# A change to a kernel

A Trainium2 kernel in raw Bass. Each change is traced through the code before it is run; then its result is given, and at the end why.

## The kernel

This version passes the check below. Parts that the changes do not touch are left out, as marked.

~~~python
from contextlib import ExitStack
import concourse.bass as bass
import numpy as np
from concourse import mybir
F32 = mybir.dt.float32
F32R = mybir.dt.float32r
U32 = mybir.dt.uint32
ALU = mybir.AluOpType
ACT = mybir.ActivationFunctionType
AX = mybir.AxisListType
ds = bass.ds
P = 128
B, S, D = 8, 512, 256
KT = D // P
TT = S // P
T = B * S
EPS_LN = 1e-5
BIG = 1e30
KVH = 16
HD = 64
def hold(ctx, nc, spent=None, side=None):
    def sb(name, shape, dt=F32):
        return ctx.enter_context(nc.sbuf_tensor(name, shape, dt, side=side))
    def ps(name, shape=(P, 512)):
        return ctx.enter_context(nc.psum_tensor(name, list(shape), F32))
    def sem(name):
        held = ctx.enter_context(nc.semaphore(name))
        if spent is not None:
            spent.append(held)
        return held
    return sb, ps, sem
# ... lines 32 to 38 left out
SLOTS = 3
NF = 1 + TOP
LEAD = 6
def layernorm_phase(nc, x_dram, ident, xh, xl, xsum, acc, w_gate, b_gate, alpha, row_sb, coef_sb, spent):
    XR = 3
    with ExitStack() as ctx:
        sb, ps, sem = hold(ctx, nc, spent)
# ... lines 46 to 57 left out
        at = sb("gt_at", [B, 8], U32)
# ... lines 59 to 71 left out
        cleared = sem("ln_cleared")
# ... lines 73 to 75 left out
        loaded = sem("gt_loaded")
# ... lines 77 to 82 left out
        def _(sp):
            for n in range(B):
# ... lines 85 to 87 left out
                if n == XR - 1:
                    sp.dma_start(wg[:], w_gate.rearrange("(k p) e -> p k e", p=P)).then_inc(loaded, 16)
                    sp.dma_start(bg[:], b_gate.rearrange("(a e) -> a e", a=1).broadcast_to([B, E0])).then_inc(loaded, 16)
                    sp.dma_start(al[:], alpha.broadcast_to([B, 1])).then_inc(loaded, 16)
            sp.wait_ge(loaded, 48)
# ... lines 93 to 95 left out
        def _(pool):
            pool.memset(ident[:], 0.0).then_inc(id_done, 1)
            pool.wait_ge(id_done, 1)
            pool.affine_select(out=ident[:], in_=ident[:], compare_op=ALU.not_equal, fill=1.0, base=0,
                               pattern=[[-1, P]], channel_multiplier=1).then_inc(id_done, 1)
            for n in range(B):
# ... lines 102 to 105 left out
                pool.memset(acc[:, :, n * S:n * S + S], 0.0).then_inc(cleared, 1)
            pool.wait_ge(cleared, B)
        @block.vector
        def _(dve):
            dve.memset(eps[:], EPS_LN).then_inc(eps_done, 1)
            def spread(n):
# ... lines 112 to 194 left out
        def _(pe):
# ... lines 196 to 205 left out
            pe.wait_ge(loaded, 48)
# ... lines 207 to 210 left out
def network_phase(nc, x_dram, w1_all, w2_all, b1_all, b2_all, ident, rows, coef, w1_early, w2_early, early_loaded,
                  xh_dram, xl_dram, acc, x1_dram, spent):
    R = B * NF
    with ExitStack() as ctx:
        sb, ps, sem = hold(ctx, nc)
# ... lines 216 to 222 left out
        hidden = sb("nw_h", [P, SLOTS, S])
# ... lines 224 to 258 left out
        def _(sp):
# ... lines 260 to 273 left out
            def load_x(b, par):
                at = b * S
                for to, src in ((xh[par], xh_dram), (xl[par], xl_dram)):
                    sp.dma_start(to[:].bitcast(F32), src[:, :, ds(at, S)]).then_inc(x_loaded[par], 16)
# ... lines 278 to 501 left out
def head_attention_phase(nc, w_heads, wo_heads, slopes, ident, xh, xl, acc, xh_dram, xl_dram, row_sb, coef_sb,
                         rows_dram, coef_dram, rows, coef, w1_all, w2_all, w1_early, w2_early, early_loaded, spent):
    with ExitStack() as ctx:
        sb, ps, sem = hold(ctx, nc, spent)
# ... lines 506 to 517 left out
        pT = [sb(f"at_pT{i}", [P, 2, TT, S]) for i in range(2)]
# ... lines 519 to 533 left out
        consts = sem("at_consts")
# ... lines 535 to 578 left out
        def _(sp):
# ... lines 580 to 600 left out
            with sp.Fori(0, KVH // 2) as jj:
                for jp in range(2):
# ... lines 603 to 606 left out
                    to, half = ((xh_dram, xh), (xl_dram, xl))[jp]
                    sp.dma_start(to[:, :, ds(jj * S, S)], half[:, :, ds(jj * S, S)].bitcast(F32)).then_inc(spilled, 16)
# ... lines 609 to 620 left out
        def _(pool):
            pool.iota(rel[:], [[-1, S]], base=S - P, channel_multiplier=1,
                      allow_small_or_imprecise_dtypes=True).then_inc(consts, 1)
            pool.wait_ge(consts, 1)
            pool.affine_select(out=rel[:], in_=rel[:], compare_op=ALU.is_ge, fill=BIG, base=S - P,
                               pattern=[[-1, S]], channel_multiplier=1).then_inc(consts, 1)
# ... lines 627 to 716 left out
        def _(dve):
# ... lines 718 to 722 left out
            dve.memset(pT[1][:], 0.0).then_inc(zeroed, 1)
            dve.wait_ge(slope_loaded, 16)
            dve.wait_ge(consts, 2)
# ... lines 726 to 744 left out
            def mask(n, u):
                N = (block_of(u // 2) + 1) * P
                wait_alone(dve, scored, n * 8 + (6 if 2 <= u < 6 else u + 1), dve_ticks)
                dve.tensor_tensor_reduce(out=p_sb[:, u, 0:N], in0=s_ps[u % 2][:, score_at(u // 2)],
                                         in1=bias[:, u % 2, S - N:S], scale=1.0, scalar=BIG, op0=ALU.add,
# ... lines 750 to 753 left out
            def turn_out(n, j, par):
                qt = block_of(j)
                dve.wait_ge(turned, n * TT + (3 if j == 1 else j + 1))
                dve.tensor_copy(pT[par][:, :, 0:qt + 1, qt * P:qt * P + HD], turned_half(0)[:, :, turned_at(j), :])\
# ... lines 758 to 810 left out
        def _(pe):
# ... lines 812 to 824 left out
            def turn_v(n, par):
                for i in range(TT):
                    ins = pe.transpose(m_ps[2][:, HD * i:HD * i + HD], vT[HD:P, P * i:P * i + P], ident[HD:P, HD:P])
# ... lines 828 to 844 left out
            def score(n, par, j, late=None):
                u, qt = 2 * j, block_of(j)
                at = slice(qt * P, qt * P + P)
# ... lines 848 to 850 left out
                for i, (q, k) in enumerate([(0, 0), (1, 0), (0, 1)]):
                    if i == 2 and late is not None:
                        late()
                    for h in range(2):
                        rows = slice(HD * h, HD * h + HD)
# ... lines 856 to 859 left out
            def turn(j):
                qt = block_of(j)
                for h in range(2):
                    for k in range(qt + 1):
                        for half in range(2):
                            rows = slice(HD * half, HD * half + HD)
                            ins = pe.transpose(turned_half(half)[:, h, turned_at(j).start + k, :],
                                               p_sb[rows, 2 * j + h, k * P:k * P + P], ident[rows, rows])
                ins.then_inc(turned, 1)
            def weigh(n, par, last=None):
                for k in range(TT):
                    if k == TT - 1 and last is not None:
                        last()
                    for h in range(2):
                        ins = pe.matmul(o_ps[HD * h:HD * h + HD, k * P:S], v[par][:, k, :],
                                        pT[par][:, h, k, k * P:S], start=(k == 0), stop=(k == TT - 1))
# ... lines 876 to 929 left out
            project_out(0, lambda: pe.wait_ge(o_low, KVH * B + 1), lambda: None, lambda: None)
RH = D // HD
# ... lines 932 to 938 stand in the diff
        stats = sb("rc_stats", [P, TT, 6])
        mv = sb("rc_mv", [P, TT, 2])
# ... lines 941 to 949 left out
        ahead = sb("rc_ahead", [P, S])
        factor = sb("rc_factor", [P, RH, S])
        yT = [sb(f"rc_yT{i}", [P, KT, S + 1]) for i in range(2)]
        v = [sb(f"rc_v{i}", [P, TT, D]) for i in range(2)]
# ... lines 954 to 959 stand in the diff
        x_loaded = [sem("rc_x_loaded0"), sem("rc_x_loaded1")]
        w_loaded = sem("rc_w_loaded")
# ... lines 962 to 965 left out
        cleared = sem("rc_cleared")
# ... lines 967 to 979 left out
        decayed = sem("rc_decayed")
        read = sem("rc_read")
# ... lines 982 to 987 stand in the diff
        def row(vector):
            return vector.rearrange("(a h) -> a h", a=1).broadcast_to([P, RH])
# ... lines 990 to 992 left out
        def _(sp):
            sp.dma_start(gam[:], row(decay)).then_inc(w_loaded, 16)
            sp.dma_start(la[:], row(log_alpha)).then_inc(w_loaded, 16)
            for i in range(2):
# ... lines 997 to 1002 stand in the diff
            for n in range(B):
                if n + 2 < B:
                    sp.wait_ge(normed, TT * (n + 1))
# ... lines 1006 to 1013 stand in the diff
                sp.wait_ge(s_stored[i], 16 * (B // 2))
        @block.gpsimd
        def _(pool):
            pool.iota(ahead[:], [[1, S]], base=-1, channel_multiplier=-1,
                      allow_small_or_imprecise_dtypes=True).then_inc(pool_chain, 1)
            for h in range(RH):
# ... lines 1020 to 1025 stand in the diff
                act.wait_ge(var_done, n * TT + TT)
                act.activation(std[:, 0, :], mv[:, :, 1], ACT.Sqrt, bias=eps[:, 0:1]).then_inc(std_done, 1)
            def rms(n):
# ... lines 1029 to 1051 left out
            for h in range(RH):
                act.activation(factor[:, h, :], ahead[:], ACT.Exp, scale=gam[:, h:h + 1], bias=la[:, h:h + 1])\
                    .then_inc(act_chain, 1)
            act.wait_ge(cleared, 1)
# ... lines 1056 to 1075 left out
        def _(dve):
# ... lines 1077 to 1091 left out
            def invert_rms(n):
                dve.wait_ge(rms_done, n + 1)
                dve.reciprocal(r1[:, n * TT:n * TT + TT], std[:, 1, :]).then_inc(r1_done, 1)
# ... lines 1095 to 1110 left out
            ins.then_inc(cleared, 1)
            dve.wait_ge(pool_chain, 1)
            dve.tensor_scalar(ahead[:], ahead[:], 0.0, None, ALU.max).then_inc(dve_chain, 1)
# ... lines 1114 to 1147 left out
        def _(pe):
            def turn(n, k):
# ... lines 1150 to 1154 left out
                for i in range(TT):
                    ins = pe.transpose(n_ps[k][:, P * i:P * i + P], y[:, n * TT + i, P * k:P * k + P], ident[:])
# ... lines 1157 to 1165 left out
            def dots(n, g, t):
# ... lines 1167 to 1169 left out
                for h in range(2):
                    rows = slice(HD * h, HD * h + HD)
# ... lines 1172 to 1233 left out
QH = 16
QD = D // QH
KV1 = 4
REP = QH // KV1
VP = 32
STEPS1 = KV1 * REP
# ... lines 1240 to 1242 left out
M_ROW = 3 * QD
PROJ = {"q0": 0, "q1": P, "kk": 2 * P, "v": 3 * P}
PROJ_COLS = 3 * P + KV1 * QD
QUARTER = P // 4
def q_features():
    m, block, half, h, r = np.ix_(range(2), range(2), range(2), range(4), range(QD // 2))
    return (m * P + block * 64 + h * QD + half * (QD // 2) + r).reshape(-1)
def rope_tables():
    inv = (1.0 / 10000.0 ** (np.arange(0, QD, 2, dtype=np.float32) / np.float32(QD))).astype(np.float32)
# ... lines 1252 to 1254 left out
    sin[:QD // 2] *= -1.0
    d = q_features()[0:P] % QD
    cos_q, sin_q = cos[d], sin[d]
    cos, sin = np.tile(cos, (P // QD, 1)), np.tile(sin, (P // QD, 1))
    k_table = np.concatenate([cos[:P // 2], sin[:P // 2]])
    return np.ascontiguousarray(np.stack([-0.25 * cos_q, -0.25 * sin_q, k_table], 1).astype(np.float32))
def spread_tables():
    table = np.zeros((P, 2, 4, P), np.float32)
    for n in range(4):
        for r in range(P):
            e, c, d = r // 64, r % 64 // QD, r % QD
            if c < 3:
                first = 64 * ((n // 2 + c // 2) % 2)
# ... lines 1268 to 1293 stand in the diff
        shares = sb("aa_shares", [P, S])
        oT = sb("aa_oT", [P, 2, S])
        nmax = sb("aa_nmax", [P, 2, TT, REP])
# ... lines 1297 to 1314 stand in the diff
        act_out = sem("aa_act_out")
        exchanged = [sem(f"aa_exchanged{m}") for m in range(2)]
        q_turned = sem("aa_q_turned")
# ... lines 1318 to 1331 left out
        shares_in = sem("aa_shares_in")
        normed = sem("aa_normed")
        acc_stored = sem("aa_acc_stored")
# ... lines 1335 to 1341 stand in the diff
        SAME = {(1, 0): "M1", (5, 0): "M2", (9, 0): "M3"}
        BEFORE = {(7, 0): "out0", (8, 0): "out1"}
        def side_job(n, s, slot):
# ... lines 1345 to 1352 left out
        ORDER = [(0, name) for name in FIRST]
# ... lines 1354 to 1358 left out
        BY_ACT = [name[0] in "Mkpqx" and name != "kk" for _, name in ORDER]
# ... lines 1360 to 1363 left out
        def out_by(i):
            return BY_ACT[0:i + 1].count(BY_ACT[i])
        def group_of(n, s):
# ... lines 1367 to 1383 stand in the diff
                    to, of = QUARTER * block, QUARTER * (block ^ 1)
                    sp.dma_start(turn2[to:to + QUARTER, m, :], turn1[of:of + QUARTER, m, :]).then_inc(exchanged[m], 16)
            def place(G):
                n, g = divmod(G, KV1)
                sp.wait_ge(act_out, out_by(PLACE[n, f"M{g}"]))
                for h in range(REP):
                    at = 64 * (h % 2) + M_ROW
                    sp.dma_start(q_all[n % 2][at:at + 2, 2 * g + h // 2, :].bitcast(F32),
                                 minusT[2 * h:2 * h + 2, :]).then_inc(placed, 16)
            def pack(G):
                pair, low = G // 2, 64 * (G % 2)
                sp.wait_ge(o_out, G + 1)
                sp.dma_start(totals[:], o_sb[QD:P:VP, :].rearrange("h (j c) -> h j c", c=QD)).then_inc(totals_in, 16)
                if pair >= 2:
                    sp.wait_ge(normed, pair - 1)
                for h in range(REP):
                    at = low + QD * h
                    sp.dma_start(o_packed[pair % 2][at:at + QD, :], o_sb[VP * h:VP * h + QD, :]).then_inc(packed, 16)
            def spread_out(G):
                pair, low = G // 2, 64 * (G % 2)
                sp.wait_ge(inverted, G + 1)
                sp.dma_start(recip_dram[G % 2].rearrange("h (j c) -> (h j) c", c=QD), recip[:]).then_inc(recip_out, 16)
# ... lines 1406 to 1408 left out
                sp.dma_start(shares[low:low + 64, :], recip_dram[G % 2].rearrange("(h a) c -> h a c", a=1)
                             .broadcast_to([REP, QD, S])).then_inc(shares_in, 16)
# ... lines 1411 to 1416 left out
            for G in range(GROUPS):
                if G + 2 < GROUPS:
                    place(G + 2)
                n, g = divmod(G + 1, KV1)
# ... lines 1421 to 1425 left out
                spread_out(G)
                if G % KV1 == KV1 - 1 and G > KV1:
                    b = G // KV1 - 1
# ... lines 1429 to 1459 stand in the diff
                pool.tensor_tensor(turn1[low, 2, :], turn1[low, 2, :], turn2[low, 2, :], ALU.add).then_inc(k_turned, 1)
                pool.wait_ge(k_turned, 2 * n + 1)
                pool.tensor_scalar(kk[low, :], turn1[low, 2, :], 1.0, 1.0, ALU.mult, ALU.mult).then_inc(k_turned, 1)
                pool.wait_ge(k_turned, 2 * n + 2)
            def turn_q(n, m):
                count = 14 * n + 7 * m
                low, high = slice(0, P // 2), slice(P // 2, P)
                pool.wait_ge(exchanged[m], 64 * (n + 1))
                pool.tensor_tensor(turn1[:, m, :], turn1[:, m, :], rope[:, 0, :], ALU.mult).then_inc(q_turned, 1)
                pool.tensor_tensor(turn2[:, m, :], turn2[:, m, :], rope[:, 1, :], ALU.mult).then_inc(q_turned, 1)
                pool.wait_ge(q_turned, count + 2)
                pool.tensor_tensor(turn1[:, m, :], turn1[:, m, :], turn2[:, m, :], ALU.add).then_inc(q_turned, 1)
                pool.wait_ge(q_turned, count + 3)
                pool.tensor_scalar(q_parts[low, m, 0, :], turn1[low, m, :], 1.0, 1.0, ALU.mult, ALU.mult).then_inc(q_turned, 1)
                pool.tensor_scalar(q_parts[high, m, 1, :], turn1[high, m, :], 1.0, 1.0, ALU.mult, ALU.mult).then_inc(q_turned, 1)
                pool.wait_ge(q_turned, count + 5)
                pool.tensor_tensor(q_parts[high, m, 0, :], turn1[low, m, :], q_parts[low, m, 0, :].bitcast(F32), ALU.subtract)\
                    .then_inc(q_turned, 1)
                pool.wait_ge(q_turned, count + 6)
                pool.tensor_tensor(q_parts[low, m, 1, :], turn1[high, m, :], q_parts[high, m, 1, :].bitcast(F32), ALU.subtract)\
# ... lines 1480 to 1489 left out
        def _(act):
            def exps(n, s, piece):
# ... lines 1492 to 1496 left out
                act.activation(pT[group_of(n, s) % 2][:, s % REP, piece * S:piece * S + N], b_ps[done % 3][:, 0:N], ACT.Exp, scale=-1.0)\
                    .then_inc(exped, 1)
            def take_k(n, g):
                act.wait_ge(made, made_by(n, f"k{g}"))
                for e in range(2):
                    row = slice(64 * e, 64 * e + M_ROW)
                    ins = act.activation(k_all[n % 2][row, e, g, :], bank_of(n, f"k{g}")[row, :], ACT.Copy)
# ... lines 1504 to 1507 left out
            def take_x(n, k):
                act.wait_ge(made, made_by(n, f"x{k}"))
                act.activation(xrT[:, k, :], bank_of(n, f"x{k}")[:], ACT.Copy, scale=g1_sb[:, k:k + 1]).then_inc(act_out, 1)
            def take_raw(n, m):
                act.wait_ge(made, made_by(n, f"q{m}"))
                act.activation(turn1[:, m, :], bank_of(n, f"q{m}")[:], ACT.Copy).then_inc(act_out, 1)
            def take_minus(n, g):
                act.wait_ge(made, made_by(n, f"M{g}"))
                if n * KV1 + g > 0:
                    act.wait_ge(placed, 16 * REP * (n * KV1 + g))
# ... lines 1518 to 1524 left out
            def take(job):
# ... lines 1526 to 1529 left out
                if job and job[1][0] == "M":
                    take_minus(job[0], int(job[1][1]))
                if job and job[1][0] == "k" and job[1] != "kk":
# ... lines 1533 to 1539 stand in the diff
            for n in range(B):
                for s in range(STEPS1):
                    G = group_of(n, s)
                    exps(n, s, 0)
                    take(late)
# ... lines 1545 to 1547 left out
                    late = side_job(n, s, 1)
# ... lines 1549 to 1552 left out
        def _(dve):
            low, high = slice(0, P // 2), slice(P // 2, P)
            def make_xr(n, i):
                if n > 0:
                    dve.wait_ge(q_turned, 14 * (n - 1) + 7 * (i // 2) + 7)
                dve.tensor_scalar(xr[:, i, :], y[:, n * TT + i, :], r1[:, n * TT + i:n * TT + i + 1], None, ALU.mult)\
                    .then_inc(xr_made, 1)
            def take_k(n):
                dve.wait_ge(made, made_by(n, "kk"))
                bank = bank_of(n, "kk")
                dve.tensor_tensor(turn1[low, 2, :], bank[low, :], rope[low, 2, :], ALU.mult)
                dve.tensor_tensor(turn2[low, 2, :], bank[high, :], rope[high, 2, :], ALU.mult).then_inc(dve_out, 1)
            def take_v(n):
                dve.wait_ge(made, made_by(n, "v"))
                dve.tensor_copy(v[n % 2][:, :, :, 0:QD], bank_of(n, "v")[:, 0:TT * KV1 * QD]
                                .rearrange("p (i g d) -> p i g d", g=KV1, d=QD)).then_inc(dve_out, 1)
            def low_k(n):
                dve.wait_ge(k_turned, 2 * n + 2)
                dve.tensor_tensor(kk[high, :], turn1[low, 2, :], kk[low, :].bitcast(F32), ALU.subtract).then_inc(k_low, 1)
# ... lines 1572 to 1575 left out
            def mask(G, h, i):
# ... lines 1577 to 1579 left out
                dve.tensor_tensor_reduce(out=a_ps[i % 2][:, 0:N], in0=a_ps[i % 2][:, 0:N], in1=hidden[:, S - N:S], scale=1.0,
                                         scalar=BIG, op0=ALU.add, op1=ALU.min, accum_out=nmax[:, G % 2, i, h:h + 1])\
                    .then_inc(masked, 1)
            def part(G):
                dve.wait_ge(masked, (G + 1) * REP * TT)
                if G > 0:
                    dve.wait_ge(made, made_by((G - 1) // KV1, f"M{(G - 1) % KV1}"))
# ... lines 1587 to 1602 left out
            def take(job):
# ... lines 1604 to 1606 left out
                if name == "kk":
                    take_k(n)
                if name == "v":
                    take_v(n)
                if name[0:3] == "out":
# ... lines 1612 to 1627 stand in the diff
                if h == 0:
                    take((0, "v"))
            part(0)
# ... lines 1631 to 1662 left out
        def _(pe):
# ... lines 1664 to 1667 left out
            def turn_x(n, k):
                pe.wait_ge(xr_made, n * TT + TT)
                bank_free(n, f"x{k}")
                for i in range(TT):
# ... lines 1672 to 1678 stand in the diff
                    ins = pe.matmul(bank_of(n, name)[:], wp[:, k, PROJ[name]:PROJ[name] + P], xrT[:, k, :],
                                    start=(k == 0), stop=(k == KT - 1))
                ins.then_inc(made, 1)
            def project_v(n):
                bank_free(n, "v")
                W = KV1 * QD
                for i in range(TT):
                    for k in range(KT):
                        ins = pe.matmul(bank_of(n, "v")[:, i * W:i * W + W], xrT[:, k, i * P:i * P + P],
                                        wp[:, k, PROJ["v"]:PROJ["v"] + W], start=(k == 0), stop=(k == KT - 1))
                ins.then_inc(made, 1)
            def spread_k(n, g):
                bank_free(n, f"k{g}")
                pe.wait_ge(k_low, n + 1)
                pe.matmul(bank_of(n, f"k{g}")[:], spread[:, 1, g, :], kk[:], start=True, stop=True).then_inc(made, 1)
            def spread_q(n, i):
# ... lines 1695 to 1697 left out
                pe.matmul(bank_of(n, f"p{i}")[:], spread[:, 0, pair_of, :], q_parts[:, m, pair_of // 2, :], start=True, stop=True)\
                    .then_inc(made, 1)
            def turn_minus(n, g):
                bank_free(n, f"M{g}")
                pe.wait_ge(parted, 2 * (n * KV1 + g) + 2)
                for i in range(TT):
                    ins = pe.transpose(bank_of(n, f"M{g}")[0:2 * REP, i * P:i * P + P],
                                       minus[:, i].rearrange("p h c -> p (h c)").bitcast(F32), ident[:])
                ins.then_inc(made, 1)
            def project_out(n, half):
                pe.wait_ge(normed, 2 * n + 2)
                bank_free(n, f"out{half}")
                for i in range(2):
                    at = (2 * half + i) * P
                    for pair in range(2):
                        ins = pe.matmul(bank_of(n, f"out{half}")[:, i * D:i * D + D], oT[:, pair, at:at + P], wo[:, pair, :],
                                        start=(pair == 0), stop=(pair == 1))
                ins.then_inc(made, 1)
            def score(G, h, i):
                n, g = divmod(G, KV1)
# ... lines 1718 to 1726 left out
                pe.matmul(a_ps[i % 2][:, 0:N], q_all[n % 2][:, head // 2, N - P:N], k_all[n % 2][:, head % 2, g, 0:N],
                          start=True, stop=True).then_inc(scored, 1)
            def piece(n, s, part):
                G, h = group_of(n, s), s % REP
                g, par = G % KV1, n % 2
# ... lines 1732 to 1738 left out
                for k, at in blocks:
                    pe.matmul(b_ps[done % 3][:, at:at + S - k * P], k_all[par][:, head % 2, g, k * P:k * P + P],
                              q_all[par][:, head // 2, k * P:S], start=(k < 3), stop=False)
                N = len(blocks) * P
                pe.matmul(b_ps[done % 3][:, 0:N], late[:], twice[:].rearrange("p a q -> p (a q)")[:, 0:N],
                          start=False, stop=True).then_inc(pieced, 1)
            def weigh(G, k):
                n, g = divmod(G, KV1)
# ... lines 1747 to 1750 left out
                for h in range(REP):
                    ins = pe.matmul(o_ps[VP * h:VP * h + VP, k * P:S], v[n % 2][:, k, g, :],
                                    pT[G % 2][:, h, BLOCK_AT[k]:BLOCK_AT[k] + S - k * P], start=(k == 0), stop=(k == TT - 1))
                if k == TT - 1:
                    ins.then_inc(weighed, 1)
            def side(job):
# ... lines 1757 to 1761 left out
                if name == "kk" or name[0] == "q":
# ... lines 1763 to 1765 left out
                if name[0] == "k" and name != "kk":
# ... lines 1767 to 1769 left out
                if name[0] == "M":
                    turn_minus(n, int(name[1]))
                if name[0:3] == "out":
# ... lines 1773 to 1786 stand in the diff
                for name in (("v",), ("q1",), ("k1",), ("p2", "p3", "M0"))[h]:
                    side((0, name))
            for h in range(REP):
                for i in range(TT):
# ... lines 1791 to 1797 stand in the diff
                    ahead = G + 2 < GROUPS
                    piece(n, s, 0)
                    if ahead:
# ... lines 1801 to 1803 left out
                    if ahead:
# ... lines 1805 to 1811 left out
                    if ahead:
# ... lines 1813 to 1816 left out
                    if ahead:
# ... lines 1818 to 1831 left out
TILES = (CH * T + E1 * (XS - 1)) // XS
STEPS_E = T // XS
LANES = TILES * XB
SPARE = S
# ... lines 1836 to 1843 left out
def route_tables():
    table = np.zeros((P, TABLE_COLS), np.float32)
# ... lines 1846 to 1856 left out
        at = W13 + c * KT * H1
# ... lines 1858 to 1863 left out
        at = t * XB + i
        pool.indirect_dma_start(xg[:, i, :], None, rows_dram, bass.IndirectOffsetOnAxis(places[:, at:at + 1], 0))\
            .then_inc(got, 16)
def routing_phase(nc, g2, gate, tables, ident, y, w1, w3, w2, w_all, owner, places, shares, xg, got, rows_dram, acc_dram):
    PARTS = 4
    PER = CH * NT // PARTS
    with ExitStack() as ctx:
        sb, ps, sem = hold(ctx, nc)
# ... lines 1872 to 1875 left out
        sb, _, _ = hold(ctx, nc, side="right")
# ... lines 1877 to 1890 left out
        late = sb("rt_late", [1, TILES, E1 - 1])
# ... lines 1892 to 1905 left out
        loaded = sem("rt_loaded")
# ... lines 1907 to 1934 left out
        block = ctx.enter_context(nc.Block())
        rows_view = rows_dram[0:T].rearrange("(n p) d -> p n d", p=P)
        acc_view = acc_dram[0:T].rearrange("(n p) d -> p n d", p=P)
        @block.sync
        def _(sp):
            sp.dma_start(g2_sb[:], g2).then_inc(loaded, 16)
            sp.dma_start(gate_sb[:], gate.rearrange("(k p) e -> p k e", p=P)).then_inc(loaded, 16)
            sp.dma_start(table[:], tables).then_inc(loaded, 16)
            last = slice((B - 1) * TT, NT)
# ... lines 1944 to 1947 left out
            for to in (rows_dram, acc_dram):
                sp.dma_start(to[T:T + SPARE].rearrange("(n p) d -> p n d", p=P), blank[:]).then_inc(others_stored, 16)
# ... lines 1950 to 1958 left out
            sp.wait_ge(loaded, 48)
# ... lines 1960 to 1962 left out
        def _(pool):
            pool.memset(blank[:], 0.0).then_inc(blanked, 1)
            pool.wait_ge(loaded, 48)
# ... lines 1966 to 2019 left out
        def _(dve):
            dve.memset(eps[:], EPS_RMS).then_inc(chain, 1)
            dve.memset(ends[:], 0.0)
            dve.wait_ge(loaded, 48)
# ... lines 2024 to 2174 left out
def expert_phase(nc, g2, w_all, w_at, ident, owner, places, shares, xg, got, rows_dram, acc_dram, x1_dram, s_dram, out_dram):
    with ExitStack() as ctx:
        sb, ps, sem = hold(ctx, nc, side="right")
# ... lines 2178 to 2222 left out
        def _(sp):
            sp.dma_start(g2_sb[:], g2).then_inc(g2_loaded, 16)
            for e in range(2):
                sp.wait_ge(unit_done, (e + 1) * STEPS_E * 2)
                for b in range(e * B // 2, (e + 1) * B // 2):
                    for to, at in zip(sides(b), (s_view[b], x_view[b])):
                        sp.dma_start(to, at).then_inc(side_loaded[b], 16)
# ... lines 2230 to 2239 left out
        def _(pool):
            for t in range(TILES):
# ... lines 2242 to 2244 left out
                for i in range(XB):
                    at = t * XB + i
                    pool.indirect_dma_start(acc_dram, bass.IndirectOffsetOnAxis(places[:, at:at + 1], 0), o_sb[t % 2][:],
# ... lines 2248 to 2320 left out
        def _(pe):
# ... lines 2322 to 2324 left out
            def turn_x(t):
# ... lines 2326 to 2328 left out
                for k in range(KT):
                    ins = pe.transpose(x_ps[:, XS * k:XS * k + XS], xg[t % XRING][:, 0, P * k:P * k + P], ident[:])
# ... lines 2331 to 2345 left out
            def turn_hidden(U):
# ... lines 2347 to 2350 left out
                for m in range(M2):
                    ins = pe.transpose(t_ps[half][:, P * m:P * m + P], hid[:, half, P * m:P * m + P], ident[:])
# ... lines 2353 to 2382 left out
def recurrent_kernel(nc, x, w_heads, wo_heads, slopes, w_gate, b_gate, alpha, w1_all, w2_all, b1_all, b2_all, w_write,
                     w_read, decay, log_alpha, w_proj, w_out, g1, ropes, spreads, g2, gate1, routes, w1, w3, w2, out):
    xh_dram = nc.dram_tensor("xh_dram", [P, KT, T], F32).ap()
    xl_dram = nc.dram_tensor("xl_dram", [P, KT, T], F32).ap()
    recip_dram = nc.dram_tensor("recip_dram", [2, REP, S], F32).ap()
    rows_dram = nc.dram_tensor("rows_dram", [B, NF], U32).ap()
    coef_dram = nc.dram_tensor("coef_dram", [B, NF], F32).ap()
    x1_dram = nc.dram_tensor("x1_dram", [B, S, D], F32).ap()
    s_dram = nc.dram_tensor("s_dram", [B, S, D], F32).ap()
    yr_dram = nc.dram_tensor("yr_dram", [T + SPARE, D], F32).ap()
    moe_dram = nc.dram_tensor("moe_dram", [T + SPARE, D], F32).ap()
    with ExitStack() as whole:
        sb, _, _ = hold(whole, nc)
        ident = sb("ident", [P, P])
        spent = []
        with ExitStack() as layer0:
            sb, _, _ = hold(layer0, nc)
# ... lines 2400 to 2407 left out
            early_loaded = layer0.enter_context(nc.semaphore("nw_early_loaded"))
            with ExitStack() as mixer:
                sb, _, _ = hold(mixer, nc)
                xh = sb("xh", [P, KT, T], F32R)
                xl = sb("xl", [P, KT, T], F32R)
                layernorm_phase(nc, x, ident, xh, xl, xsum, acc, w_gate, b_gate, alpha, row_sb, coef_sb, spent)
                head_attention_phase(nc, w_heads, wo_heads, slopes, ident, xh, xl, acc, xh_dram, xl_dram, row_sb, coef_sb,
                                     rows_dram, coef_dram, rows, coef, w1_all, w2_all, w1_early, w2_early, early_loaded, spent)
            network_phase(nc, x, w1_all, w2_all, b1_all, b2_all, ident, rows, coef, w1_early, w2_early, early_loaded,
                          xh_dram, xl_dram, acc, x1_dram, spent)
        with ExitStack() as layer1:
            sb, _, _ = hold(layer1, nc)
# ... lines 2420 to 2427 stand in the diff
                owner = sb("owner", [1, TILES], U32)
                places = sb("places", [P, LANES], U32)
                shares = sb("shares", [P, LANES])
                xg = [sb(f"xg{i}", [P, XB, D]) for i in range(XRING)]
                got = [sem(f"rows_got{i}") for i in range(XRING)]
                routing_phase(nc, g2, gate1, routes, ident, y, w1, w3, w2, w_all, owner, places, shares, xg, got, yr_dram,
                              moe_dram)
                expert_phase(nc, g2, w_all, w_at, ident, owner, places, shares, xg, got, yr_dram, moe_dram, x1_dram, s_dram, out)
def lay_out(inputs):
# ... lines 2437 to 2441 left out
    def halves_exchanged(w):
        return w.reshape(D, -1, 2, QD // 2)[:, :, ::-1].reshape(D, -1)
# ... lines 2444 to 2448 left out
    return {
# ... lines 2450 to 2460 left out
        "w_write": np.ascontiguousarray(a["L1_attn_W_write"].T),
        "w_read": np.ascontiguousarray(a["L1_attn_W_read"].T),
        "decay": a["L1_attn_decay"],
        "log_alpha": a["L1_attn_log_alpha"],
        "w_proj": join([wq[:, q_features()], wk, halves_exchanged(wk), wv], 1),
        "w_out": np.ascontiguousarray(a["L1_ffn_wo"].reshape(2, P, D).transpose(1, 0, 2)),
        "g1": by_partition(a["L1_ffn_g1"]),
        "ropes": rope_tables(),
        "spreads": spread_tables(),
# ... lines 2470 to 2488 left out
~~~

## The check

Each version is built for the chip and then run in the instruction-level simulator with its race detector on. The run must end, and the outputs must be finite and agree with the reference within bounds. A version can fail by a data race, a semaphore race, a deadlock, NaN or inf, wrong values, a read of memory that it has not written, or a refusal by the build. The simulator fills memory that was never written with NaN and refuses most reads of bytes that still belong to an earlier tile. The race detector takes semaphore waits and drains, with what follows from them, as order. Queue order serves between TensorE's matmuls and transposes, except in the row-tile case below; on another engine it does not order a compute instruction's write after an earlier compute instruction's read, whatever the distance. It also counts as data races, when nothing orders them, two engines on one PSUM bank and 32-partition quadrant, reads included; two matmuls from different row tiles of one tiling mode into one bank and quadrant; and two Pool instructions in which different Q7 cores both read or both write the same 16 partitions, the cores being counted from each operand's start partition. A wait on an engine's compute instruction covers its earlier compute instructions. Most reads of SBUF or PSUM bytes last written under another tensor's name are refused, padding included.

## Change 1, to the kernel above

~~~diff
--- before.py
+++ after.py
@@ -932,7 +932,7 @@
 WIDTHS = [S - P * i for i in range(TT)]
 STARTS = [sum(WIDTHS[:i]) for i in range(TT)]
 EPS_RMS = 1.1920928955078125e-07
-def recurrence_phase(nc, x1_dram, w_write, w_read, decay, log_alpha, ident, y, r1, s_dram):
+def recurrence_phase(nc, x1_dram, w_write, w_read, decay, log_alpha, ident, y, r1, s_dram, ahead_tiles, ahead_srcs):
     with ExitStack() as ctx:
         sb, ps, sem = hold(ctx, nc)
         x_in = [sb(f"rc_x{i}", [P, TT, D]) for i in range(2)]
@@ -954,6 +954,11 @@
         prod = sb("rc_prod", [P, RH, sum(WIDTHS)])
         readT = sb("rc_readT", [P, KT, S])
         s_sb = [sb(f"rc_s{i}", [P, TT, D]) for i in range(2)]
+        zeros = sb("rc_zeros", [P, KV1, S])
+        ones = sb("rc_ones", [QD, S])
+        spread_in = sb("rc_spread_in", [P, 2 * S])
+        wp, wo, g1_sb, rope, spread, hidden, v_next, k_all, late, twice = ahead_tiles
+        w_proj, w_out, g1, ropes, spreads = ahead_srcs
         n_ps = [ps(f"rc_n_ps{k}") for k in range(2)]
         d_ps = [[ps(f"rc_d_ps{t}{h}") for h in range(2)] for t in range(2)]
         r_ps = [ps(f"rc_r_ps{k}") for k in range(2)]
@@ -982,6 +987,10 @@
         read_out = sem("rc_read_out")
         mixed = sem("rc_mixed")
         s_done = sem("rc_s_done")
+        next_loaded = sem("rc_next_loaded")
+        set_up = sem("rc_set_up")
+        k_cleared = sem("rc_k_cleared")
+        ones_placed = sem("rc_ones_placed")
         x_view = x1_dram.rearrange("b (i p) d -> b p i d", p=P)
         s_view = s_dram.rearrange("b (i p) d -> b p i d", p=P)
         block = ctx.enter_context(nc.Block())
@@ -997,6 +1006,16 @@
                 sp.dma_start(x_in[i][:], x_view[i]).then_inc(x_loaded[i], 16)
             sp.dma_start(ww[:], w_write.rearrange("(k p) n -> p k n", p=P)).then_inc(w_loaded, 16)
             sp.dma_start(wr[:], w_read.rearrange("(k p) n -> p k n", p=P)).then_inc(w_loaded, 16)
+            sp.dma_start(spread_in[:], spreads.rearrange("p a b c -> p (a b c)")).then_inc(next_loaded, 16)
+            for to, src in ((g1_sb, g1), (wp, w_proj.rearrange("(k p) n -> p k n", p=P)), (rope, ropes), (wo, w_out)):
+                sp.dma_start(to[:], src).then_inc(next_loaded, 16)
+            def place_ones():
+                sp.wait_ge(k_cleared, 4)
+                for i in range(2):
+                    for e in range(2):
+                        at = 64 * e + M_ROW
+                        for g in range(KV1):
+                            sp.dma_start(k_all[i][at:at + QD, e, g, :].bitcast(F32), ones[:]).then_inc(ones_placed, 16)
             def store(n):
                 sp.wait_ge(s_done, 2 * n + 2)
                 sp.dma_start(s_view[n], s_sb[n % 2][:]).then_inc(s_stored[n % 2], 16)
@@ -1006,8 +1025,12 @@
                     sp.dma_start(x_in[n % 2][:], x_view[n + 2]).then_inc(x_loaded[n % 2], 16)
                 if n >= 2:
                     store(n - 2)
+                if n == B // 2:
+                    place_ones()
             store(B - 2)
             store(B - 1)
+            sp.wait_ge(next_loaded, 80)
+            sp.wait_ge(ones_placed, 16 * 4 * KV1)
             sp.wait_ge(w_loaded, 64)
             for i in range(2):
                 sp.wait_ge(x_loaded[i], 16 * (B // 2))
@@ -1020,6 +1043,28 @@
                 pool.wait_ge(act_chain, 3 + h)
                 pool.affine_select(out=factor[:, h, :], in_=factor[:, h, :], compare_op=ALU.is_ge, fill=0.0,
                                    base=-1, pattern=[[1, S]], channel_multiplier=-1).then_inc(pool_chain, 1)
+            pool.memset(hidden[:], 0.0).then_inc(set_up, 1)
+            pool.memset(ones[:], 0.0).then_inc(set_up, 1)
+            pool.memset(zeros[:], 0.0).then_inc(set_up, 1)
+            for i in range(2):
+                pool.memset(v_next[i][:], 1.0).then_inc(set_up, 1)
+            pool.wait_ge(set_up, 5)
+            pool.affine_select(out=hidden[:], in_=hidden[:], compare_op=ALU.is_ge, fill=BIG, base=S - P,
+                               pattern=[[-1, S]], channel_multiplier=1).then_inc(set_up, 1)
+            pool.memset(ones[0:2, :], 1.0).then_inc(set_up, 1)
+            pool.wait_ge(set_up, 7)
+            for i in range(2):
+                for e in range(2):
+                    other = slice(64 - 64 * e, P - 64 * e)
+                    if 2 * i + e > 0:
+                        pool.wait_ge(k_cleared, 2 * i + e)
+                    pool.tensor_copy(k_all[i][other, e, :, :], zeros[other, :, :]).then_inc(k_cleared, 1)
+            pool.wait_ge(k_cleared, 4)
+            pool.wait_ge(next_loaded, 80)
+            pool.tensor_copy(spread[:].rearrange("p a b c -> p (a b c)"), spread_in[:]).then_inc(set_up, 1)
+            for i in range(2):
+                pool.tensor_copy(twice[:, i, :], ident[:]).then_inc(set_up, 1)
+            pool.tensor_copy(late[:], hidden[:, S - P:S]).then_inc(set_up, 1)
         @block.scalar
         def _(act):
             def roots(n):
@@ -1268,26 +1313,18 @@
                 table[first + QUARTER * (d // 8) + 8 * (2 * (n % 2) + e) + d % 8, 0, n, r] = 1.0
                 table[(c % 2) * 64 + n * QD + d, 1, n, r] = 1.0
     return table
-def attention_phase(nc, w_proj, w_out, g1, ropes, spreads, ident, y, r1, recip_dram, acc_dram):
+def attention_phase(nc, ahead, ident, y, r1, recip_dram, acc_dram):
     with ExitStack() as ctx:
         sb, ps, sem = hold(ctx, nc)
-        wp = sb("aa_wp", [P, KT, PROJ_COLS])
-        wo = sb("aa_wo", [P, 2, D])
-        g1_sb = sb("aa_g1", [P, KT])
-        rope = sb("aa_rope", [P, 3, S])
-        spread = sb("aa_spread", [P, 2, 4, P], F32R)
-        hidden = sb("aa_hidden", [P, S])
+        wp, wo, g1_sb, rope, spread, hidden, v, k_all, late, twice = ahead
         xrT = sb("aa_xrT", [P, KT, S])
         turn1 = sb("aa_turn1", [P, 3, S])
         turn2 = sb("aa_turn2", [P, 3, S])
         xr = turn2[:, 0:2, :].rearrange("p a (i d) -> p (a i) d", d=D)
-        ones = turn1[P // 2:P // 2 + QD, 2, :]
         minusT = turn2[P // 2:P // 2 + 2 * REP, 2, :]
         q_parts = sb("aa_q_parts", [P, 2, 2, S], F32R)
         kk = sb("aa_kk", [P, S], F32R)
-        v = [sb(f"aa_v{i}", [P, TT, KV1, VP]) for i in range(2)]
         q_all = [sb(f"aa_q{i}", [P, QH // 2, S], F32R) for i in range(2)]
-        k_all = [sb(f"aa_k{i}", [P, 2, KV1, S], F32R) for i in range(2)]
         pT = [sb(f"aa_pT{i}", [P, REP, WIDTH]) for i in range(2)]
         o_sb = sb("aa_o", [P, S])
         o_packed = [sb(f"aa_o_packed{i}", [P, S]) for i in range(2)]
@@ -1297,18 +1334,10 @@
         minus = sb("aa_minus", [P, TT, REP, 2], F32R)
         totals = sb("aa_totals", [P, QD])
         recip = sb("aa_recip", [P, QD])
-        late = sb("aa_late", [P, P], F32R)
-        twice = sb("aa_twice", [P, 2, P], F32R)
         a_ps = [ps(f"aa_a_ps{i}") for i in range(2)]
         b_ps = [ps(f"aa_b_ps{i}") for i in range(3)]
         o_ps = ps("aa_o_ps")
         m_ps = [ps(f"aa_m_ps{i}") for i in range(2)]
-        loaded = sem("aa_loaded")
-        tables_loaded = sem("aa_tables_loaded")
-        consts = sem("aa_consts")
-        cleared = sem("aa_cleared")
-        ones_placed = sem("aa_ones_placed")
-        set_up = sem("aa_set_up")
         xr_made = sem("aa_xr_made")
         made = sem("aa_made")
         dve_out = sem("aa_dve_out")
@@ -1335,7 +1364,7 @@
         acc_view = acc_dram[0:T].rearrange("(n p) d -> p n d", p=P)
         block = ctx.enter_context(nc.Block())
         GROUPS = B * KV1
-        FIRST = ["x0", "x1", "kk", "q0", "k0", "p0", "p1", "v", "q1", "k1", "p2", "p3", "M0", "k2", "k3", "p4", "p5", "p6", "p7"]
+        FIRST = ["x0", "x1", "q0", "kk", "k0", "p0", "p1", "v", "q1", "k1", "p2", "p3", "M0", "k2", "k3", "p4", "p5", "p6", "p7"]
         NEXT = {(0, 0): "x0", (0, 1): "x1", (1, 1): "q0", (2, 0): "kk", (2, 1): "q1", (3, 1): "v", (4, 0): "k0",
                 (6, 1): "p0", (7, 1): "p1", (8, 1): "p2", (9, 1): "k1", (10, 0): "p3", (11, 0): "k2", (12, 0): "p4",
                 (12, 1): "k3", (13, 0): "M0", (13, 1): "p5", (14, 0): "p6", (15, 0): "p7"}
@@ -1367,17 +1396,6 @@
             return n * KV1 + s // REP
         @block.sync
         def _(sp):
-            for to, src in ((g1_sb, g1), (wp, w_proj.rearrange("(k p) n -> p k n", p=P))):
-                sp.dma_start(to[:], src).then_inc(loaded, 16)
-            sp.dma_start(rope[:], ropes).then_inc(tables_loaded, 16)
-            sp.dma_start(pT[1][:].rearrange("p h c -> p (h c)")[:, 0:2 * S], spreads.rearrange("p a b c -> p (a b c)")).then_inc(tables_loaded, 16)
-            sp.dma_start(wo[:], w_out).then_inc(tables_loaded, 16)
-            sp.wait_ge(consts, 4)
-            for i in range(2):
-                for e in range(2):
-                    at = 64 * e + M_ROW
-                    for g in range(KV1):
-                        sp.dma_start(k_all[i][at:at + QD, e, g, :].bitcast(F32), ones).then_inc(ones_placed, 16)
             def exchange(n, m):
                 sp.wait_ge(act_out, out_by(PLACE[n, f"q{m}"]))
                 for block in range(4):
@@ -1429,31 +1447,12 @@
                     sp.wait_ge(dve_out, out_by(PLACE[b, "out1"]))
                     sp.dma_start(acc_view[:, b * TT:b * TT + TT, :], y[:, b * TT:b * TT + TT, :]).then_inc(acc_stored, 16)
             sp.wait_ge(acc_stored, 16 * (B - 1))
-            sp.wait_ge(loaded, 32)
-            sp.wait_ge(tables_loaded, 48)
-            sp.wait_ge(ones_placed, 16 * 4 * KV1)
             sp.wait_ge(placed, 16 * REP * GROUPS)
             sp.wait_ge(totals_in, 16 * GROUPS)
             sp.wait_ge(packed, 16 * REP * GROUPS)
             sp.wait_ge(shares_in, 16 * GROUPS)
         @block.gpsimd
         def _(pool):
-            pool.memset(hidden[:], 0.0).then_inc(consts, 1)
-            pool.wait_ge(consts, 1)
-            pool.memset(ones, 0.0).then_inc(consts, 1)
-            pool.wait_ge(consts, 2)
-            pool.memset(pT[0][:, :, 0:S], 0.0).then_inc(cleared, 1)
-            pool.affine_select(out=hidden[:], in_=hidden[:], compare_op=ALU.is_ge, fill=BIG, base=S - P,
-                               pattern=[[-1, S]], channel_multiplier=1).then_inc(consts, 1)
-            pool.wait_ge(consts, 3)
-            pool.memset(ones[0:2, :], 1.0).then_inc(consts, 1)
-            pool.wait_ge(consts, 4)
-            for i in range(2):
-                for e in range(2):
-                    pool.wait_ge(cleared, 2 * i + e + 1)
-                    other = slice(64 - 64 * e, P - 64 * e)
-                    pool.tensor_copy(k_all[i][other, e, :, :], pT[0][other, :, 0:S]).then_inc(cleared, 1)
-            pool.wait_ge(cleared, 5)
             def turn_k(n):
                 pool.wait_ge(dve_out, out_by(PLACE[n, "kk"]))
                 low = slice(0, P // 2)
@@ -1533,7 +1532,6 @@
                     take_k(job[0], int(job[1][1]))
                 if job and job[1][0] == "p":
                     take_q(job[0], int(job[1][1]))
-            act.wait_ge(loaded, 32)
             for name in FIRST:
                 take((0, name))
             late = None
@@ -1612,16 +1610,8 @@
                     take_out(n, int(name[3]))
             for i in range(TT):
                 make_xr(0, i)
-            for i in range(2):
-                dve.memset(v[i][:], 1.0)
-            dve.wait_ge(tables_loaded, 48)
-            dve.tensor_copy(spread[:].rearrange("p a b c -> p (a b c)"), pT[1][:].rearrange("p h c -> p (h c)")[:, 0:2 * S]).then_inc(set_up, 1)
-            for i in range(2):
-                dve.tensor_copy(twice[:, i, :], ident[:]).then_inc(set_up, 1)
             take_k(0)
             low_k(0)
-            dve.wait_ge(consts, 4)
-            dve.tensor_copy(late[:], hidden[:, S - P:S]).then_inc(set_up, 1)
             for h in range(REP):
                 for i in range(TT):
                     mask(0, h, i)
@@ -1672,7 +1662,7 @@
                     ins = pe.transpose(bank_of(n, f"x{k}")[:, P * i:P * i + P], xr[:, i, P * k:P * k + P], ident[:])
                 ins.then_inc(made, 1)
             def project(n, name):
-                if name == "kk":
+                if name == "kk" or n == 0:
                     pe.wait_ge(act_out, out_by(PLACE[n, "x1"]))
                 bank_free(n, name)
                 for k in range(KT):
@@ -1773,14 +1763,10 @@
                     project_out(n, int(name[3]))
             turn_x(0, 0)
             turn_x(0, 1)
-            pe.wait_ge(loaded, 32)
-            for name in ("kk", "q0"):
+            for name in ("q0", "kk"):
                 side((0, name))
-            pe.wait_ge(set_up, 1)
             for name in ("k0", "p0", "p1"):
                 side((0, name))
-            pe.wait_ge(cleared, 5)
-            pe.wait_ge(ones_placed, 16 * 4 * KV1)
             for h in range(REP):
                 for i in range(TT):
                     score(0, h, i)
@@ -1791,7 +1777,6 @@
                     score(1, h, i)
                 for name in (("k2",), ("k3", "p4"), ("p5",), ("p6", "p7"))[h]:
                     side((0, name))
-            pe.wait_ge(set_up, 4)
             for n in range(B):
                 for s in range(STEPS1):
                     G, h = group_of(n, s), s % REP
@@ -2420,8 +2405,16 @@
             w_at = -(-nc.sbuf_base // 32) * 32
             y = sb("y", [P, B * TT, D])
             r1 = sb("r1", [P, B * TT])
-            recurrence_phase(nc, x1_dram, w_write, w_read, decay, log_alpha, ident, y, r1, s_dram)
-            attention_phase(nc, w_proj, w_out, g1, ropes, spreads, ident, y, r1, recip_dram, moe_dram)
+            attention = layer1.enter_context(ExitStack())
+            sb, _, _ = hold(attention, nc)
+            ahead = (sb("aa_wp", [P, KT, PROJ_COLS]), sb("aa_wo", [P, 2, D]), sb("aa_g1", [P, KT]), sb("aa_rope", [P, 3, S]),
+                     sb("aa_spread", [P, 2, 4, P], F32R), sb("aa_hidden", [P, S]),
+                     [sb(f"aa_v{i}", [P, TT, KV1, VP]) for i in range(2)],
+                     [sb(f"aa_k{i}", [P, 2, KV1, S], F32R) for i in range(2)], sb("aa_late", [P, P], F32R),
+                     sb("aa_twice", [P, 2, P], F32R))
+            recurrence_phase(nc, x1_dram, w_write, w_read, decay, log_alpha, ident, y, r1, s_dram, ahead, (w_proj, w_out, g1, ropes, spreads))
+            attention_phase(nc, ahead, ident, y, r1, recip_dram, moe_dram)
+            attention.close()
             with ExitStack() as experts:
                 sb, _, sem = hold(experts, nc, side="right")
                 w_all = nc.alloc_sbuf_tensor_at("w_all", [P, E1, W_EXPERT], F32R, offset=w_at)
~~~

### Trace

1. Hunks in order.
 - `recurrence_phase` gains two parameters, tiles `zeros`, `ones`, `spread_in`, and semaphores `next_loaded`, `set_up`, `k_cleared`, `ones_placed`.
 - Its SP stream gains five table loads, `place_ones` at `n == B // 2`, and two closing waits.
 - Its Pool stream gains the memsets, the mask build, the `k_all` clears and copies into `spread`, `twice`, `late`.
 - `attention_phase` takes ten tiles as `ahead`; their allocations, six semaphores, the setup blocks on SP, Pool and DVE, and the waits on ACT, DVE and PE go.
 - `FIRST` swaps `kk` and `q0`; `project` waits for `x1` whenever `n == 0`; the PE order matches.
 - The kernel body allocates the ten tiles in an `attention` stack, closed after `attention_phase`.

2. Space in the recurrence. Moved tiles per partition: wp 3584, wo 2048, g1 32, rope 6144, spread 4096, hidden 2048, v 4096, k 32768, late 512, twice 1024, total 56352. With ident 512, y 32768 and r1 128 this is 89760. Printed `rc_` tiles: x 8192, stats and mv 128, ahead 2048, factor 8192, yT about 8256, v 8192, prod 4·1280·4 = 20480, readT 4096, s 8192, zeros 8192, ones 2048, spread_in 4096, total 82112. The sum is 171872 against about 212992. Lines 941 to 949 are left out; about 41 KB remains for them. The total cannot be finished, but the printed part leaves wide room. In attention the same tiles live as before, in another order.

3. Does `next_loaded` reach 80 and mean all five loads? One load of `spread_in`, then g1, wp, rope, wo: 5·16 = 80. Both waits ask for the full total, so no partial count is trusted, as the Trainium skill's DMA page demands. `spread_in` is [P, 1024] and `spreads` is [P,2,4,P], 1024 per partition. Shapes agree.

4. Pool `set_up`: hidden 1, ones 2, zeros 3, v_next 4 and 5; wait 5. `affine_select` on hidden gives 6, `memset(ones[0:2])` gives 7; wait 7. Every increment is Pool's. Is any memset read by another Q7 core too early? The first `k_all` copy reads `zeros[64:128]`, whose memset counted cores from partition 0. The Trainium skill's GPSIMD page warns that consecutive Pool instructions are no barrier between cores; `pool.wait_ge(set_up, 7)` stands between, so this closes.

5. `k_all` clears. Trips (i,e) = (0,0), (0,1), (1,0), (1,1) write partitions 64:128 of e=0 and 0:64 of e=1, with waits of 1, 2 and 3 before the later trips and 4 after. Each increments by one. Core numbering shifts by operand start, but these waits order each pair. `zeros` is F32 and the output F32R, both in SBUF; start partitions are 0 and 64. Pool touches no PSUM here.

6. `place_ones`: SP waits `k_cleared` ≥ 4. Pool reaches that after set_up 7, so both writes of `ones` are complete. Destinations are rows 48:64 for e=0 and 112:128 for e=1, disjoint from the cleared 64:128 of e=0 and 0:64 of e=1. Together with ACT's rows 0:48 and 64:112 the matrix is fully written. DMAs: 2·2·4 = 16, total 256, and the wait is 16·4·4 = 256. `ones` [16, 512] matches each destination. Rows 0 and 1 are ones, the others zero, as the removed code made.

7. Can SP at n=4 hang? Pool needs `act_chain` 3+h, produced by ACT's factor work ahead of its `cleared` wait; nothing on Pool before `k_cleared` 4 waits for SP's stores. Pool's `next_loaded` wait needs loads issued before SP's loop. There is no cycle in the printed lines.

8. Pool's last copies. `spread` after `next_loaded` 80; `twice` reads ident, made in layer 0; `late` reads hidden columns 384:512, whose select was covered by wait 7. They write F32R. 0 and 1 are exact in any rounding. BIG only has to drive `exp(-1e30)` to zero, so a different rounding of it changes nothing. Their writes run to the end of the block with no later wait on `set_up`. Attention's readers rely on the end of `nc.Block()`, the same boundary by which `y` and `r1` pass from the recurrence; the two blocks are separate, so the pending question is only whether a Pool engine instruction is covered at that exit. The exit code is not printed; the routing phase also reads `y` with no semaphore shared with attention.

9. Name clashes. `ahead` is a tile in the recurrence and the parameter tuple is `ahead_tiles`; `v` is kept apart as `v_next`. In attention, `ahead = G + 2 < GROUPS` binds only inside PE's function, after the tuple was unpacked outside. Names in lines 941 to 949 are left out.

10. Attention without `loaded`, `tables_loaded`, `consts`, `cleared`, `ones_placed`, `set_up`. Each remaining reader (among them `g1_sb` in take_x, `wp` in project, `rope` in take_k and turn_q, `hidden` in mask, `late` and `twice` in piece, `v` columns 16:32 in weigh) reads bytes written in the earlier block under the same tensor. Did a removed wait also order something else? The pT[0] memset and pT[1] load went with their waits, so ACT's `exps` has no earlier writer to follow. `ones` in turn1 is gone, so DVE's `turn1[low, 2]` write has no DMA neighbour.

11. pT coverage: the memset covered only 0:512 of each head in pT[0], so weigh over all block columns cannot have rested on it; the exps write the pieces.

12. The swap. Positions: x0 0, x1 1, q0 2, kk 3, k0 4, p0 5. PE sends turn_x twice, then q0, kk, k0, p0, p1, which matches. q0 reuses the bank of x0 if banks alternate, so it would no longer wait for x1 through `bank_free`; both halves of xrT are needed. `if name == "kk" or n == 0` waits act_out ≥ out_by(x1) = 2, which closes this. ACT's counts: x0 1, x1 2, q0 3, k0 4; DVE's kk is 1, all from `BY_ACT`. k0 then follows q0's evacuation and p0 follows kk's. `bank_free`'s body is left out, but it is called by name and place.

13. Does the exchange overwrite xr too early? SP waits act_out 3, ACT waits made for q0, PE issues q0 after both transposes. The DMA into turn2[:, 0] therefore follows the last read of xr. Could kk coming later deadlock? kk needs only x1; DVE's take_k(0) leads to Pool's turn_k, then low_k, then k0. ACT takes q0 before k0. Whichever of turn_k and turn_q Pool runs first, its inputs come without k0.

14. Stack order: `attention.close()` runs before `w_all` and before the right-side tiles; y and r1 lie below. `w_at` is computed before y, unchanged.

15. Weighing: counts, bytes and writers agree in every printed place. The riskiest new accesses are the `k_all` ones DMA, closed by `sp.wait_ge(k_cleared, 4)` and disjoint rows, and the first q0 projection, closed by the widened `project` wait. What remains is the unprinted block exit and the unprinted sizes and names. The forecast is a pass.

Verdict before the run: it passes the check (chance of passing: 84 in 100).

### Result

The version passed the check.

## Why change 1 passed

A near version failed with a data race:

~~~text
RaceCondition: Single-core race (core 0)
WRITE(aa_xrT) without proper synchronization with prior op READ(aa_xrT) which is PE instruction #15016, but this WRITE is only synchronized with PE instructions through #15014.
Prior Instruction I-10686 :  PE Matmult out=[dt.float32@aa_m_ps0_set:[[512, 128], [1, 512]]] in=[dt.float32@aa_xrT_set+512:[[1024, 128], [1, 512]], dt.float32@aa_wp_set+448:[[896, 128], [1, 128]]] start_tensor_calc=False stop_tensor_calc=True tile_size=(128, 128) tile_position=(0, 0)  update:S[aa_made]++1
[cut]
~~~

From that version to this one:

~~~diff
--- before.py
+++ after.py
@@ -1663,5 +1663,5 @@
                 ins.then_inc(made, 1)
             def project(n, name):
-                if name == "kk":
+                if name == "kk" or n == 0:
                     pe.wait_ge(act_out, out_by(PLACE[n, "x1"]))
                 bank_free(n, name)
~~~

The change could most easily have broken at the reordered first projections. `FIRST` and the PE stream now put `q0` before `kk`, and `project` used to wait only for `kk`. For n = 0, `turn_x(0, 0)` and `turn_x(0, 1)` are followed at once by `q0`, whose product for k = 1 reads `xrT[:, 1, :]`, which ACT writes in `take_x(0, 1)`. The message puts `q0` in `aa_m_ps0`; if the banks alternate, as is likely, `bank_free` orders it only after the evacuation of `x0`. The widened test `if name == "kk" or n == 0:` makes PE wait for `act_out` ≥ `out_by(PLACE[n, "x1"])`, which is 2.

The near version lacks `or n == 0`. Its message names a PE matmul reading `aa_xrT_set+512` (k = 1) and `aa_wp_set+448` (row k = 1, column 0, hence `q0`). The message does not name the writer; it is likely ACT's `x1` copy, ordered with PE only through #15014, while the read is #15016. So the half was read before it was written. In the kernel before the change, `kk` came first and its wait also covered `q0`, later on the same queue. The rule, from the check's text, is that only waits and drains order two engines.

On a chip. No chip run of this version is shown, and a pass in the simulator leaves that open.

The trace in hindsight. The forecast was right. Step 12 decided it: it asked whether `q0` still waits for `x1` and closed this with the widened test; the near version's run confirms both the hazard and the closing line. Recounted: 56352 + 33408 = 89760 and 89760 + 82112 = 171872 bytes, 80 for `next_loaded`, 256 for `ones_placed`, `out_by` of `x1` equal to 2. Steps 2, 8, 9, 11, 12 and 13 rested partly on left-out lines: `rc_` sizes, the block exit, names, the width of `pT`, `bank_free` and Pool's order. The pass settles the doubts on space, names and the block exit as far as the check goes.

To carry over. When a change reorders the first jobs of a PE stream, check which input wait the job formerly in front supplied to those behind it, and that the new first job has a wait for every half of its operand, not only for its PSUM bank.
